# Four-layer graph attention network over 4096 nodes with a dense fallback

A Trainium2 kernel in raw Bass, and a series of changes to it. Each change is traced through the code, then its result is given.

A first phase finds each node's neighbours, ranks the nodes by degree and writes a sorted payload; flags computed on the chip choose between the sparse code and a dense fallback. Each sparse layer walks 32 tiles of 128 nodes, for which GpSimd gathers neighbour rows by indirect DMA into slots of the SBUF buffer `ring`. The vector engine forms scores and weights the rows, the scalar engine does the exponentials and copies out of PSUM, and the tensor engine sums the weighted rows through an identity matmul and projects the next layer's table. Semaphores such as `scored`, `p_ok`, `weighed`, `agg`, `x_new`, `tabbed` and `tab_out` carry per-tile counts that order the engines.

## The inputs

The reference program's inputs, by name, type and shape:

~~~text
x: float32 [4096, 256]
adj: int32 [4096, 4096]
L0_gnn_W: float32 [256, 256]
L0_gnn_a: float32 [4, 128]
L1_gnn_W: float32 [256, 256]
L1_gnn_a: float32 [512, 1]
L2_gnn_weights: float32 [4, 256, 64]
L2_gnn_biases: float32 [4, 64]
L2_gnn_phis: float32 [4, 128, 1]
L3_gnn_Wq: float32 [256, 256]
L3_gnn_bq: float32 [256]
L3_gnn_Wk: float32 [256, 256]
L3_gnn_bk: float32 [256]
L3_gnn_Wv: float32 [256, 256]
L3_gnn_bv: float32 [256]
~~~

## The kernel

This version passes the check below. Parts that the changes do not touch are left out, as marked.

~~~python
import concourse.bass as bass
from concourse import mybir
from contextlib import ExitStack
F32 = mybir.dt.float32
BF16 = mybir.dt.bfloat16
FP8 = mybir.dt.float8e4
I32 = mybir.dt.int32
I16 = mybir.dt.int16
ALU = mybir.AluOpType
ACT = mybir.ActivationFunctionType
AX = mybir.AxisListType.X
P = 128
N = 4096
D = 256
T = N // P
SLOTS = 24
EPS = 1e-5
GW = D + 8
REACH = 4900.0
DEEP = 5
PAST = 1e30
KS = (23, 14, 13, 12, 12, 11, 11, 10, 10, 10, 9, 9, 9, 9, 8, 8, 8, 8, 8, 7, 7, 7, 7, 6, 6, 6, 6, 5, 5, 5, 4, 3)
DOWN = tuple(range(T))
MIXED = (5, 6, 7, 8, 31, 28, 0, 11, 17, 29, 24, 10, 4, 9, 26, 18, 1, 3, 16, 14, 21, 13, 30, 2, 20, 12, 19, 27, 15, 25, 22, 23)
PAY = 2 * D + 8 + SLOTS
FLOATS = 30100
SPARED = 3
LATE = 4
SOON = 1 + P * (T - LATE)
EARLY = ((), (6,) * 4, (6,) * 4, (5,) * 4)
class Layer:
    def __init__(self, n, heads, slope, big, order):
        self.n, self.heads, self.slope, self.big, self.order = n, heads, slope, big, order
        self.hd = D // heads
        self.row = (D + 5, D + 2 + SLOTS // 2, D + 8, 2 * D)[n]
        self.slot = max(self.row, D + 8) if n < 3 else self.row
        self.at, self.after = [], []
LAYERS = [Layer(0, 4, 0.2, 1e30, DOWN), Layer(1, 1, 0.01, 9e15, DOWN), Layer(2, 4, 0.2, 1e9, DOWN),
# ... lines 39 to 50 left out
lay_ring()
def wide(ap, axis, n):
    a = ap.unsqueeze(axis)
    shape = list(a.shape)
    shape[axis] = n
    return a.to_broadcast(shape)
class Steps:
    def __init__(self, sem):
        self.sem, self.n = sem, 0
    def up(self):
        self.n += 1
        return self.n
# ... lines 63 to 85 left out
LOADS = (3, 3, 5, 6)
class Dense:
    def __init__(self, nc, ctx, own, io):
        self.io = io
        sem = lambda n: ctx.enter_context(nc.semaphore("g_" + n))
        self.load, self.store, self.made = sem("load"), sem("store"), sem("made")
        self.w_load, self.v_load = sem("w_load"), sem("v_load")
        self.vec, self.act, self.mat = sem("vec"), sem("act"), sem("mat")
        sb = lambda n, s, d=F32: own.enter_context(nc.sbuf_tensor("d_" + n, s, d))
        dr = lambda n, s: nc.dram_tensor("d_" + n, s, F32).ap()
        self.c16 = sb("c", [P, N])
        self.a16 = sb("a", [P, N])
        self.mk = sb("mk", [P, N])
        self.adj = sb("adj", [P, N], I32)
        self.srow = sb("srow", [P, N])
        self.cols = sb("cols", [P, N])
        self.v = sb("v", [P, T, D])
        self.kt = sb("kt", [P, 2, N])
        self.ident = sb("ident", [P, P])
        self.one = sb("one", [1, P])
        self.rowid = sb("rowid", [P, 1])
        self.rows_ = sb("rows", [P, T])
        self.wx = sb("wx", [P, 2, 3 * D])
        self.bx = sb("bx", [1, 3 * D])
        self.ab = sb("ab", [P, 2, D])
        self.x = sb("x", [P, D])
        self.h = sb("h", [P, D])
        self.hT = sb("hT", [P, 2, P])
        self.pr = sb("pr", [P, 3 * D])
        self.qT = sb("qT", [P, 2, P])
        self.y = sb("y", [P, D])
        self.st = sb("st", [P, 16])
        self.s = sb("s", [P, 4])
        self.xd = [io["x"]] + [dr(f"x{n}", [N, D]) for n in range(1, 4)] + [io["out"]]
        self.vd, self.hd = dr("vd", [N, D]), dr("hd", [N, D])
        self.sid, self.sjd = dr("sid", [N, 4]), dr("sjd", [4, N])
        self.qd, self.kd = dr("qd", [P, 2, N]), dr("kd", [P, 2, N])
        self.rd = dr("rd", [P, T])
    def parts(self, L):
        cols = 3 * D if L.n == 3 else D + 2 * L.heads
        return [(0, min(cols, 512), 1)] + ([(512, cols, 2)] if cols > 512 else [])
    def weight_steps(self, L):
        return 0 if L.n == 3 else (8 if L.n == 2 else 4)
    def project_steps(self, L):
        v = 6 + 1 + len(self.parts(L)) + (2 if L.n == 3 else 0)
        p = 1 + len(self.parts(L)) + (2 if L.n == 3 else 0)
        return v, p, {0: 3, 1: 4, 2: 3, 3: 3}[L.n]
    def mask_steps(self, L):
        return 9 if L.n == 3 else (3 if L.n == 2 else 2)
    def head_steps(self, L):
        return (8 if L.n == 3 else 3) + 2 + 8 + 2, (8 if L.n == 3 else 0) + 8 + 1
    def head_loads(self, L):
        return 0 if L.n == 3 else 1
    def attend_steps(self, L):
        v, p = self.head_steps(L)
        return (self.mask_steps(L) + 4 * v * (L.heads // 4) + (v if L.heads == 1 else 0) + self.end_steps(L),
                (8 if L.n == 3 else 0) + L.heads * p, L.heads + (1 if L.n == 0 else 0),
                1 + (1 if L.n in (2, 3) else 0) + (1 if L.n < 3 else 0) + L.heads * self.head_loads(L) + 1
                + (1 if L.n == 1 else 0))
    def end_steps(self, L):
        return {0: 3, 1: 2, 2: 1, 3: 1}[L.n]
# ... lines 147 to 156 left out
    def scalar(self, e):
# ... lines 158 to 163 left out
        for L in LAYERS:
# ... lines 165 to 168 left out
            with e.Fori(0, T) as i:
# ... lines 170 to 178 left out
                else:
                    H = L.heads
# ... lines 181 to 414 left out
class Sparse:
    def __init__(self, nc, ctx, io, ps):
        self.io, self.ps = io, ps
        sem = lambda n: ctx.enter_context(nc.semaphore("s_" + n))
# ... lines 419 to 445 left out
        dr = lambda n, s, d=F32: nc.dram_tensor("s_" + n, s, d).ap()
# ... lines 447 to 450 left out
        def sb(n, s, d=F32, c=ctx):
            return c.enter_context(nc.sbuf_tensor("s_" + n, s, d))
# ... lines 453 to 477 left out
        with ExitStack() as own:
# ... lines 479 to 489 left out
            self.over = s2("over", [P, 9, 8])
    def bank(self, b, a=0, n=512):
        return self.ps[:, 512 * b + a:512 * b + a + n]
    def rows(self, L, n):
        t = L.order[n]
        return self.ring[:, L.at[n]:L.at[n] + (KS[t] + 1) * L.slot].rearrange("p (k w) -> p k w", w=L.slot)
    def query(self, n):
        L = LAYERS[3]
        a = L.at[n] + (KS[L.order[n]] + 1) * L.slot
        return self.ring[:, a:a + D]
    def asked_for(self, n):
        return self.bank(4 if n % 2 == 0 else 6, 0, D)
    def total_y(self, n):
        return self.bank(2 + n % 2, 0, D)
    def landed(self, L, n):
        every = lambda M, c: sum(KS[M.order[m]] for m in range(c) if m % 8 == n % 8)
        return 16 * (sum(every(M, T) for M in LAYERS[0:L.n]) + every(L, n + 1))
    def own_landed(self, L, n):
        return 16 * ((4 * L.n + n // 8 + 1) if L.n < 3 else 12 + 2 * (n // 8 + 1))
    def units(self, l, n):
        return 16 + T * (l - 1) + n
    def norms(self, l, n):
        return 8 + T * (l - 1) + n
    def stored(self, l, n):
        return 128 * (l - 1) + (16 if l < 3 else 32) * (n // 4 + 1)
    def scores(self, L, n):
        k, H = KS[L.order[n]] + 1, L.heads
        part = lambda a: a[:, 0:k * H].rearrange("p (k h) -> p k h", h=H)
        return part(self.sc[:, n % 2, :]), part(self.bank(n % 2, 0, 96))
    def project_bank(self, n):
        return 7 if n % 2 == 0 else 5
    def sp_dma(self, e, out, src, sem):
        e.dma_start(out, src, allow_slow_non_contiguous=True).then_inc(sem, 16)
    def sp_weights(self, e, L):
        ab = self.tmp[:, 0, :].rearrange("p (s n) -> p s n", s=2)
        for out, src in weight_loads(L, self.io, self.wx, self.bx, ab):
            self.sp_dma(e, out, src, self.w_in)
    def sp_look(self, e):
# ... lines 528 to 552 left out
        self.sp_dma(e, self.flag_d, self.flag_i(), self.flag)
    def flag_i(self):
        return self.flag_t[0:1, :]
    def sp_sorted(self, e):
        pay = self.pay_d.rearrange("(t p) d -> p t d", p=P)
        e.wait_ge(self.sent, 16 * T)
        e.wait_ge(self.tab0_out, 16 * 16)
        e.wait_ge(self.rank_out, 16)
        for g in range(4):
            self.sp_dma(e, self.vals[:, 8 * g:8 * g + 8, :], pay[:, 8 * g:8 * g + 8, 2 * D + 8:PAY], self.vals_in[g])
        self.sp_own(e, LAYERS[0], 0)
        for g in range(8):
            self.sp_dma(e, self.xs[:, 4 * g:4 * g + 4, :], pay[:, 4 * g:4 * g + 4, 0:D], self.xs_in[g])
            if g % 2 == 1:
                self.sp_own(e, LAYERS[0], g // 2 + 1)
        e.wait_ge(self.lists, 1)
        self.sp_dma(e, self.tab_d[1][1:N + 1, :].rearrange("(t p) d -> p t d", p=P)[:, :, D + 2:D + 2 + SLOTS // 2],
                    self.lst16[:].rearrange("p t s -> p (t s)").bitcast(F32).rearrange("p (t s) -> p t s", t=T),
                    self.lists_out)
    def sp_own(self, e, L, n):
# ... lines 573 to 576 left out
        if L.after[n]:
            e.wait_ge(self.agg, L.after[n])
        if L.n:
            e.wait_ge(self.tab_out[t % 4], self.stored(L.n, t))
# ... lines 581 to 587 left out
    def sp_layer(self, e, L):
# ... lines 589 to 596 left out
        if L.n == 2:
            e.wait_ge(self.sym_ok, 1)
            self.sp_dma(e, self.sym_d, self.sym_i(), self.sym)
            e.wait_ge(self.bs_ok, 1)
# ... lines 601 to 605 left out
    def gp_look(self, e):
        ident, incl = self.ident, self.incl[:].rearrange("p d t -> p (d t)")
        e.memset(ident[:], 0.0).then_inc(self.made)
        e.wait_ge(self.made, 1)
        e.affine_select(out=ident[:], in_=ident[:], compare_op=ALU.not_equal, fill=1.0, base=0, pattern=[[-1, P]],
                        channel_multiplier=1).then_inc(self.made)
        e.memset(self.ones[:], 1.0).then_inc(self.made)
        e.iota(self.bits_f[:], [[-16, 8]], base=135, channel_multiplier=1,
               allow_small_or_imprecise_dtypes=True).then_inc(self.made)
        e.memset(self.wrow_f[:], 0.0).then_inc(self.made)
        bits = self.bits_f[:]
# ... lines 617 to 622 left out
        e.iota(self.wrow_f[:, :, 0:8], [[8, T], [1, 8]], base=0, channel_multiplier=0,
               allow_small_or_imprecise_dtypes=True).then_inc(self.made)
        e.memset(incl[:, 0:P], 0.0).then_inc(self.made)
        e.wait_ge(self.made, 9)
# ... lines 627 to 629 left out
        e.wait_ge(self.made, 11)
        e.memset(self.past[0:1, D:D + 4], -PAST).then_inc(self.made)
        e.memset(self.past[0:1, D + 4:D + 5], 0.0).then_inc(self.made)
        e.iota(self.small[:, 0, :], [[P, T]], base=1, channel_multiplier=1,
               allow_small_or_imprecise_dtypes=True).then_inc(self.ruled)
        e.iota(self.ramp[:], [[-1, SLOTS], [0, T]], base=SLOTS, channel_multiplier=0,
               allow_small_or_imprecise_dtypes=True).then_inc(self.ruled)
        e.memset(self.eps[:], EPS).then_inc(self.ruled)
        for room in sorted(set(KS)):
            degrees = [d for d in range(1, SLOTS) if sum(k >= d for k in KS) == sum(k >= room for k in KS)]
            a, b = SLOTS - 1 - degrees[-1], SLOTS - degrees[0]
            e.memset(self.most[:, a:b], float(P * sum(k >= room for k in KS))).then_inc(self.ruled)
    def gp_send(self, e):
        e.wait_ge(self.ranked, 2)
        for t in range(T):
            if t % 4 == 0:
                e.wait_ge(self.picked, t // 4 + 1)
                e.wait_ge(self.tabbed, t + 4)
            e.indirect_dma_start(self.pay_d, bass.IndirectOffsetOnAxis(ap=self.rank_i[:, t:t + 1], axis=0),
                                 self.pay[:, t, :], None).then_inc(self.sent, 16)
    def gp_gather(self, e, L, n, a, b):
        t = L.order[n]
        g = self.rows(L, n)
        early = b < KS[t]
        if L.n == 0:
            e.wait_ge(self.listed, t // 8 + 1)
        if a == 0 and L.after[n]:
            e.wait_ge(self.agg, L.after[n])
        table = self.tab_d[L.n][0:SOON, :] if early else self.tab_d[L.n]
        for k in range(a, b):
            e.indirect_dma_start(g[:, k, 0:L.row], None, table,
                                 bass.IndirectOffsetOnAxis(ap=self.idx[:, t, k:k + 1], axis=0)).then_inc(self.gat[n % 8], 16)
    def gp_home(self, e, n):
        t = LAYERS[3].order[n]
        e.wait_ge(self.x_new, 3 * T + n + 1)
        e.indirect_dma_start(self.io["out"], bass.IndirectOffsetOnAxis(ap=self.home[:, t:t + 1], axis=0),
                             self.xs[:, t, :], None).then_inc(self.out, 16)
    def gp_layer(self, e, L):
        soon = len(EARLY[L.n])
        if L.n == 0:
            e.wait_ge(self.tab0_out, 16 * 16)
            e.wait_ge(self.rank_out, 16)
            e.wait_ge(self.past_out, 16 * 4)
        else:
# ... lines 674 to 677 left out
            for n in range(soon):
                if L.n == 1:
                    e.wait_ge(self.sorted, n + 1)
                self.gp_gather(e, L, n, 0, EARLY[L.n][n])
            for j in range(4):
                e.wait_ge(self.tab_out[j], self.stored(L.n, T - 4 + j))
            if L.n == 1:
                e.wait_ge(self.sorted, T)
        for n in range(T):
            self.gp_gather(e, L, n, EARLY[L.n][n] if n < soon else 0, KS[L.order[n]])
# ... lines 688 to 693 left out
    def act_look(self, e):
        e.wait_ge(self.made, 3)
        e.activation(self.onesb[:], self.ones[:], ACT.Copy).then_inc(self.copied)
        e.wait_ge(self.shifted_w, 1)
        e.activation(self.bits[:, 0:8], self.bits_i[:].bitcast(F32), ACT.Copy).then_inc(self.copied)
        e.activation(self.bits[:, 8:9], self.ones[:, 0:1], ACT.Copy).then_inc(self.copied)
        e.wait_ge(self.made, 8)
        e.activation(self.wrow[:], self.wrow_f[:].rearrange("p r w -> p (r w)"), ACT.Copy).then_inc(self.copied)
# ... lines 702 to 731 left out
    def act_keys(self, e, s):
        words = self.ps[:, 0:2048].rearrange("p (j n) -> p j n", j=4)[:, :, 0:9 * T].rearrange("p j (r w) -> p j r w", w=9)
        e.wait_ge(self.piled, 4 * s + 4)
        if s >= 2:
            e.wait_ge(self.worded, s - 1)
        e.activation(self.piles[:, s % 2], words[:, :, :, 8], ACT.Copy).then_inc(self.keyed)
        e.activation(self.keys[:, s % 2].rearrange("p j (r w) -> p j r w", w=8), words[:, :, :, 0:8],
                     ACT.Copy).then_inc(self.keyed)
    def act_hidden2(self, e, m):
        st = self.st4
        e.wait_ge(self.normed, m // 2 + 1)
        e.wait_ge(self.turned, m)
        for j in range(2):
            t = 2 * m + j
            e.activation(self.hb[:, j, :], self.pay[:, t, 0:D], ACT.Relu, bias=st[:, 44 + t % 4:45 + t % 4],
                         scale=st[:, 40 + t % 4:41 + t % 4]).then_inc(self.hidden)
    def act_turned2(self, e, m):
        e.wait_ge(self.turned, m + 1)
        e.wait_ge(self.projected, 2 * m)
        e.activation(self.hT[:].rearrange("p j k m -> p (j k m)"), self.bank(6), ACT.Copy).then_inc(self.hT_ok)
    def act_rows2(self, e, m):
        for t in (2 * m, 2 * m + 1):
            e.wait_ge(self.projected, t + 1)
            e.activation(self.pay[:, t, D:2 * D + 8], self.bank(7, 0, D + 8), ACT.Copy).then_inc(self.tabbed)
        e.wait_ge(self.tabbed, 2 * m + 2)
        e.dma_start(self.tab_d[0][0:N, :].rearrange("(t p) d -> p t d", p=P)[:, 2 * m:2 * m + 2, 0:D + 4],
                    self.pay[:, 2 * m:2 * m + 2, D:2 * D + 4], allow_slow_non_contiguous=True).then_inc(self.tab0_out, 16)
    def act_scale(self, e, l, n):
        st, a = self.stat[:, 16 * (n % 2):16 * (n % 2) + 16], self.as_
        e.wait_ge(self.var_ok, self.norms(l, n) + 1)
        e.activation(st[:, 8:9], st[:, 7:8], ACT.Ln, bias=self.eps[:]).then_inc(self.a)
        e.wait_ge(self.a, a.up())
        e.activation(st[:, 10:11], st[:, 8:9], ACT.Exp, scale=-0.5).then_inc(self.a)
        e.wait_ge(self.a, a.up())
        e.activation(st[:, 11:12], st[:, 12:13], ACT.Copy, scale=st[:, 10:11]).then_inc(self.a)
        e.wait_ge(self.a, a.up())
    def act_hidden(self, e, l, n):
        st = self.stat[:, 16 * (n % 2):16 * (n % 2) + 16]
        self.act_scale(e, l, n)
        if l == 1:
            if n >= 4:
                e.wait_ge(self.tab_out[n % 4], self.stored(1, n - 4))
            h = self.tb[:, n % 4, 0:D]
        else:
            e.wait_ge(self.turned, self.units(l, n) - 1)
            h = self.hb[:, n % 2, :]
        e.activation(h, self.xs[:, n, :], ACT.Relu, bias=st[:, 11:12], scale=st[:, 10:11]).then_inc(self.hidden)
    def act_turned(self, e, l, n):
        j = n % 2
        e.wait_ge(self.turned, self.units(l, n) + 1)
        e.wait_ge(self.projected, T * l + n - 1)
        if l == 3 and n > 1:
            e.wait_ge(self.q_proj, n - 1)
        e.activation(self.hT[:, j].rearrange("p k m -> p (k m)"), self.bank(6, 0, D), ACT.Copy).then_inc(self.hT_ok)
    def act_row(self, e, l, n):
        L = LAYERS[l]
        H = L.heads
        tb, o = self.tb[:, n % 4, :], self.bank(self.project_bank(n))
        rows, kept = slice(P * n, P * n + P), slice(P * n + 1, P * n + P + 1)
        e.wait_ge(self.projected, T * l + n + 1)
        if l > 1:
            e.wait_ge(self.tab_out[n % 4], self.stored(l, n - 4) if n >= 4 else self.stored(l - 1, 28 + n))
        if l == 1:
            e.activation(tb[:, D:D + 2], o[:, D:D + 2], ACT.Copy).then_inc(self.tabbed)
        elif l == 2:
            e.activation(tb[:, 0:D + 2 * H], o[:, 0:D + 2 * H], ACT.Copy).then_inc(self.tabbed)
        else:
            e.wait_ge(self.q_proj, n + 1)
            e.activation(tb[:, 2 * D:3 * D], self.bank(4, 0, D), ACT.Copy, scale=-0.125)
            e.activation(tb[:, 0:2 * D], o, ACT.Copy).then_inc(self.tabbed)
        e.wait_ge(self.tabbed, T * l + n + 1)
        if l < 3:
            e.dma_start(self.tab_d[l][kept, 0:D + 2 * H], tb[:, 0:D + 2 * H],
                        allow_slow_non_contiguous=True).then_inc(self.tab_out[n % 4], 16)
        else:
            e.dma_start(self.tab_d[3][kept, :], tb[:, 0:2 * D],
                        allow_slow_non_contiguous=True).then_inc(self.tab_out[n % 4], 16)
            e.dma_start(self.q_d[rows, :], tb[:, 2 * D:3 * D],
                        allow_slow_non_contiguous=True).then_inc(self.tab_out[n % 4], 16)
    def act_exp(self, e, L, n):
        s, p = self.scores(L, n)
        j = n % 2
        e.wait_ge(self.scored, T * L.n + n + 1)
        for h in range(L.heads):
            m = e.activation(p[:, :, h], s[:, :, h], ACT.Exp, bias=self.least[:, j, h:h + 1], scale=-1.0,
                             accum_out=self.total[:, j, h:h + 1])
        m.then_inc(self.p_ok)
    def act_below(self, e, n):
        em = self.em[:, n % 2, :]
        e.wait_ge(self.agg, n + 1)
        e.activation(em, self.total_y(n), ACT.Relu, scale=-1.0).then_inc(self.ex_in)
        e.wait_ge(self.ex_in, n + 1)
        e.activation(em, em, ACT.Exp, scale=-1.0).then_inc(self.ex_out)
    def act_asked(self, e, n):
        L = LAYERS[3]
        e.wait_ge(self.own_in[n % 8], self.own_landed(L, n))
        if n > 1:
            e.wait_ge(self.scored, 3 * T + n - 1)
        e.activation(self.asked_for(n), self.query(n), ACT.Copy).then_inc(self.asked)
    def act_spare(self, e, n):
        L = LAYERS[3]
        g, p = self.rows(L, n), self.few[:, n % 2]
        e.wait_ge(self.spare_ok, n + 1)
        for k in range(SPARED):
            for h in range(4):
                v = g[:, k, D + 64 * h:D + 64 * h + 64]
                m = e.activation(v, v, ACT.Copy, scale=p[:, k, h:h + 1])
        m.then_inc(self.spared)
    def act_layer(self, e, L):
        l = L.n + 1
        e.preload_act_table_set("natural_log_exp_and_others")
        if l == 1:
            e.wait_ge(self.ruled, 3 + len(set(KS)))
        if l == 4:
            self.act_asked(e, 0)
            self.act_asked(e, 1)
        for n in range(T):
            self.act_exp(e, L, n)
            if l == 4:
                if n + 2 < T:
                    self.act_asked(e, n + 2)
                if n:
                    self.act_spare(e, n - 1)
                continue
            if n > 1:
                self.act_row(e, l, n - 2)
            if n:
                if l == 1:
                    self.act_below(e, n - 1)
                self.act_hidden(e, l, n - 1)
                self.act_turned(e, l, n - 1)
        if l == 1:
            self.act_below(e, T - 1)
        if l < 4:
            self.act_hidden(e, l, T - 1)
            self.act_row(e, l, T - 2)
            self.act_turned(e, l, T - 1)
            self.act_row(e, l, T - 1)
        else:
            self.act_spare(e, T - 1)
    def vec_weights(self, e, L):
        wx, bx, tmp, vs, H = self.wx, self.bx, self.tmp, self.vs, L.heads
        e.wait_ge(self.w_in, 16 * sum(LOADS[0:L.n + 1]))
        if L.n == 3:
            b = bx[0:1, 0:3 * D]
# ... lines 877 to 902 left out
    def bias_part(self, n):
        return self.tmp[0:1, n, 0:384].bitcast(BF16)
    def vec_stats(self, e, l, n):
        vs, st = self.vs, self.stat[:, 16 * (n % 2):16 * (n % 2) + 16]
        e.bn_stats(st[:, 0:6], self.xs[:, n, :]).then_inc(self.v)
        e.wait_ge(self.v, vs.up())
        e.wait_ge(self.hidden, T * l + n - 1)
        e.bn_aggr(st[:, 6:8], st[:, 0:6]).then_inc(self.v)
        e.wait_ge(self.v, vs.up())
        e.tensor_scalar(st[:, 12:13], st[:, 6:7], -1.0, None, ALU.mult).then_inc(self.var_ok)
# ... lines 913 to 931 left out
    def vec_norm4(self, e, s):
# ... lines 933 to 943 left out
        e.wait_ge(self.v, vs.n)
        e.tensor_scalar(st[:, 32:36], mv[:, :, 1], EPS, None, ALU.add).then_inc(self.var_ok)
        e.wait_ge(self.rooted, s + 1)
        e.reciprocal(st[:, 40:44], st[:, 36:40]).then_inc(self.v)
        e.wait_ge(self.v, vs.up())
        e.scalar_tensor_tensor(st[:, 44:48], mv[:, :, 0], -1.0, st[:, 40:44], ALU.mult, ALU.mult).then_inc(self.normed)
    def vec_largest(self, e, to, values):
        vs, at = self.vs, [0] * 4
        for step in range(5):
            for j in range(4):
# ... lines 954 to 956 left out
                if step % 2 == 0:
                    e.max(to[:, j, a:a + 8], values[:, j, :]).then_inc(self.v)
                else:
                    e.match_replace(values[:, j, :], to[:, j, a - 4:a + 4], values[:, j, :], 0.0).then_inc(self.v)
                at[j] = vs.up()
        e.wait_ge(self.v, vs.n)
    def vec_degrees(self, e, s):
        e.wait_ge(self.keyed, 2 * s + 1)
        e.tensor_reduce(self.deg[:, 4 * s:4 * s + 4], self.piles[:, s % 2], AX, ALU.add).then_inc(self.v)
        e.wait_ge(self.v, self.vs.up())
    def vec_words(self, e, s):
        e.wait_ge(self.keyed, 2 * s + 2)
        self.vec_largest(e, self.w24, self.keys[:, s % 2])
        if s < 7:
            e.tensor_reduce(self.deg[:, 4 * s:4 * s + 4], self.piles[:, s % 2], AX, ALU.add).then_inc(self.worded)
            if s == 6:
                e.wait_ge(self.worded, 7)
    def vec_rank(self, e):
        vs = self.vs
        flat = lambda a: a.rearrange("p d t -> p (d t)")
        incl, hot, ones = self.incl[:], self.hot[:], SLOTS * T
        every, before = self.ps[:, 0:ones], self.ps[:, 1024:1024 + ones]
        e.wait_ge(self.ruled, 3 + len(set(KS)))
        e.tensor_tensor(hot, self.ramp[:], wide(self.deg[:], 1, SLOTS), ALU.is_equal).then_inc(self.hot_ok)
        e.wait_ge(self.placed, 1)
        e.tensor_tensor_scan(flat(incl), every, flat(hot), 0.0, ALU.add, ALU.max).then_inc(self.v)
        e.wait_ge(self.v, vs.up())
        e.tensor_tensor(self.fits[:], incl[:, 0:SLOTS - 1, T - 1], self.most[:], ALU.is_le).then_inc(self.v)
        e.wait_ge(self.v, vs.up())
        e.tensor_tensor(flat(incl), flat(incl), before, ALU.add).then_inc(self.v)
# ... lines 987 to 992 left out
        e.wait_ge(self.ranked, 2)
        e.tensor_scalar(self.rank_f[:], self.rank_f[:], -1.0, float(N), ALU.mult, ALU.add).then_inc(self.ranked)
    def vec_decode(self, e, s):
        vs = self.vs
        K = self.w24[:].rearrange("p j n -> p (j n)")
# ... lines 998 to 1002 left out
        e.wait_ge(self.v, vs.up())
        e.tensor_scalar(wi, wi, 255, None, ALU.bitwise_and).then_inc(self.v)
        e.wait_ge(self.v, vs.up())
        e.tensor_copy(wf, wi).then_inc(self.v)
# ... lines 1007 to 1079 left out
    def vec_lists(self, e):
        vs = self.vs
        for g in range(4):
            part = slice(8 * g, 8 * g + 8)
            vals, gap = self.vals[:, part, :], self.gap[:, part, :]
            e.wait_ge(self.vals_in[g], 16)
            e.tensor_scalar(gap, vals, 0.0, float(N + 1), ALU.is_equal, ALU.mult).then_inc(self.v)
            e.wait_ge(self.v, vs.up())
            e.scalar_tensor_tensor(self.idx[:, part, :], gap, -1.0, vals, ALU.add, ALU.add).then_inc(self.listed)
        e.tensor_copy(self.lst16[:], self.vals[:]).then_inc(self.lists)
        e.tensor_scalar(self.home[:], self.vals[:, :, SLOTS - 1], -1.0, None, ALU.add).then_inc(self.v)
        vs.up()
        e.memset(self.over[:], 0.0).then_inc(self.v)
        vs.up()
        e.memset(self.hits[:], 0.0).then_inc(self.v)
        e.wait_ge(self.v, vs.up())
    def vec_scores(self, e, L, n):
# ... lines 1097 to 1099 left out
        e.wait_ge(self.own_in[n % 8], self.own_landed(L, n))
        e.wait_ge(self.gat[n % 8], self.landed(L, n))
        e.scalar_tensor_tensor(s, g[:, :, D:D + H], -1.0, wide(mine, 1, k + 1), ALU.mult, ALU.subtract).then_inc(self.v)
        e.wait_ge(self.v, vs.up())
        e.scalar_tensor_tensor(s, s, L.slope, s, ALU.mult, ALU.min).then_inc(self.v)
        e.wait_ge(self.v, vs.up())
        e.tensor_reduce(self.least[:, j, 0:H], s.rearrange("p k h -> p h k"), AX, ALU.min).then_inc(self.scored)
    def vec_dots(self, e, n):
        vs, L, j = self.vs, LAYERS[3], n % 2
# ... lines 1109 to 1112 left out
        e.wait_ge(self.asked, n + 1)
        e.wait_ge(self.gat[n % 8], self.landed(L, n))
        e.tensor_tensor(keys, keys, wide(self.asked_for(n), 1, k + 1), ALU.mult).then_inc(self.v)
        e.wait_ge(self.v, vs.up())
# ... lines 1117 to 1119 left out
        e.wait_ge(self.v, vs.up())
        e.tensor_reduce(self.least[:, j, :], s.rearrange("p k h -> p h k"), AX, ALU.min).then_inc(self.scored)
    def normals(self, L, n):
        return T * {0: 0, 2: 1, 3: 2}[L.n] + n + 1
    def vec_normal(self, e, L, n):
        vs, H, k, j = self.vs, L.heads, KS[L.order[n]], n % 2
        p, total = self.scores(L, n)[1], self.total[:, j, 0:H]
        e.wait_ge(self.p_ok, T * L.n + n + 1)
        e.reciprocal(total, total).then_inc(self.v)
        e.wait_ge(self.v, vs.up())
        if L.n == 3:
            a = SPARED
            e.tensor_tensor(self.few[:, j], p[:, 0:a], wide(total, 1, a), ALU.mult).then_inc(self.spare_ok)
            e.tensor_tensor(p[:, a:], p[:, a:], wide(total, 1, k + 1 - a), ALU.mult).then_inc(self.normal)
        elif L.n != 1:
            e.tensor_tensor(p, p, wide(total, 1, k + 1), ALU.mult).then_inc(self.normal)
    def vec_places(self, e, n):
        vs, k = self.vs, KS[n]
        m = -(-k // 8) * 8
        found, values, to = self.place[:], self.hits[:, n, 0:m], self.met_at[:, 0:k]
        e.tensor_copy(self.hits[:, n, 0:k], self.rows(LAYERS[0], n)[:, 0:k, D + 4]).then_inc(self.v)
        e.wait_ge(self.v, vs.up())
        for a in range(0, m, 8):
            if a:
                e.match_replace(values, found[:, a - 8:a], values, 0.0).then_inc(self.v)
                e.wait_ge(self.v, vs.up())
            e.max(found[:, a:a + 8], values).then_inc(self.v)
            e.wait_ge(self.v, vs.up())
        e.tensor_scalar(to, found[:, 0:k], 0.0, float(N + 1), ALU.is_gt, ALU.mult).then_inc(self.v)
        e.wait_ge(self.v, vs.up())
        c = self.soonest(n)
        if c:
            e.tensor_tensor(to, to, found[:, 0:k], ALU.subtract).then_inc(self.v)
            e.wait_ge(self.v, vs.up())
            e.tensor_scalar(self.over[:, n, 0:c], to[:, 0:c], float(SOON - 1), 0.0, ALU.subtract, ALU.max).then_inc(self.v)
            e.wait_ge(self.v, vs.up())
            e.tensor_scalar(to[:, 0:c], to[:, 0:c], float(SOON - 1), None, ALU.min).then_inc(self.v)
            e.wait_ge(self.v, vs.up())
            e.tensor_copy(self.idx[:, n, 0:k], to).then_inc(self.sorted)
        else:
            e.tensor_tensor(self.idx[:, n, 0:k], to, found[:, 0:k], ALU.subtract).then_inc(self.sorted)
    def soonest(self, t):
        return max([EARLY[L.n][L.order.index(t)] for L in LAYERS[1:] if L.order.index(t) < len(EARLY[L.n])] + [0])
    def vec_mutual(self, e, n):
        vs = self.vs
        k = KS[n]
        theirs = self.rows(LAYERS[1], n)[:, 0:k, D + 2:D + 2 + SLOTS // 2].bitcast(I16)
        met = self.met[:, 0:k, :]
        e.tensor_scalar(met, theirs, self.vals[:, n, SLOTS - 1:SLOTS], None, ALU.is_equal).then_inc(self.v)
        e.wait_ge(self.v, vs.up())
        e.tensor_reduce(self.hits[:, n, 0:k], met, AX, ALU.add).then_inc(self.v)
        vs.up()
    def sym_i(self):
        return self.missed[0:1, 1:2].bitcast(I32)
    def vec_symmetric(self, e):
        vs, hits, gap = self.vs, self.hits[:], self.gap[:]
        e.tensor_scalar(gap, self.vals[:], 0.0, None, ALU.is_gt).then_inc(self.v)
        e.wait_ge(self.v, vs.up())
        e.memset(gap[:, :, SLOTS - 1:SLOTS], 0.0).then_inc(self.v)
        e.wait_ge(self.v, vs.up())
        e.scalar_tensor_tensor(hits, hits, -1.0, gap, ALU.add, ALU.mult).then_inc(self.v)
        e.wait_ge(self.v, vs.up())
        e.reduce_sum(self.missed[:, 2:3], hits.rearrange("p t s -> p (t s)"), AX).then_inc(self.v)
        vs.up()
        e.reduce_sum(self.missed[:, 3:4], self.over[:].rearrange("p t s -> p (t s)"), AX).then_inc(self.v)
        e.wait_ge(self.v, vs.up())
        e.tensor_tensor(self.missed[:, 0:1], self.missed[:, 2:3], self.missed[:, 3:4], ALU.subtract).then_inc(self.missed_ok)
        e.tensor_scalar(gap, self.vals[:], 0.0, PAST, ALU.is_equal, ALU.mult).then_inc(self.v)
        vs.up()
        e.wait_ge(self.met_sum, 1)
        e.tensor_scalar(self.sym_i(), self.bank(4, 0, 1)[0:1, :], 0.0, None, ALU.is_equal).then_inc(self.sym_ok)
    def pieces(self, L, n):
        a, b = SPARED if L.n == 3 else 0, KS[L.order[n]] + 1
        c = (a + b + 1) // 2
        return [(a, c), (c, b)] if c < b else [(a, b)]
    def vec_weigh(self, e, L, n):
        H, v0 = L.heads, D if L.n == 3 else 0
        p, parts = self.scores(L, n)[1], self.pieces(L, n)
        if L.n == 1:
            e.wait_ge(self.p_ok, T + n + 1)
        else:
            e.wait_ge(self.normal, self.normals(L, n))
        for a, b in parts:
            g = self.rows(L, n)[:, a:b, v0:v0 + D].rearrange("p k (h d) -> p k h d", h=H)
            e.tensor_tensor(g, g, wide(p[:, a:b], 3, L.hd), ALU.mult).then_inc(self.weighed, 2 // len(parts))
    def vec_finish(self, e, L, n):
        vs, t = self.vs, L.order[n]
        x, y = self.xs[:, t, :], self.total_y(n)
        e.wait_ge(self.agg, T * L.n + n + 1)
        if L.n == 0:
            e.wait_ge(self.xs_in[t // 4], 16)
            e.wait_ge(self.ex_out, n + 1)
            e.scalar_tensor_tensor(x, y, 0.0, x, ALU.max, ALU.add).then_inc(self.v)
            e.wait_ge(self.v, vs.up())
            e.scalar_tensor_tensor(x, self.em[:, n % 2, :], -1.0, x, ALU.add, ALU.add).then_inc(self.x_new)
        elif L.n == 1:
            e.scalar_tensor_tensor(x, y, self.total[:, n % 2, 0:1], x, ALU.mult, ALU.add).then_inc(self.x_new)
        else:
            e.tensor_tensor(x, x, y, ALU.add).then_inc(self.x_new)
        e.wait_ge(self.x_new, T * L.n + n + 1)
    def vec_apart(self, e, n):
        x = self.xs[:, n, :]
        e.wait_ge(self.tabbed, T + n + 1)
        e.tensor_tensor(x, x, self.bank(self.project_bank(n), 0, D), ALU.add).then_inc(self.hw_ok)
    def vec_layer(self, e, L):
        l = L.n + 1
        if L.n == 0:
            self.vec_lists(e)
        if L.n == 1:
            e.wait_ge(self.hw_ok, T)
        if L.n == 2:
            self.vec_symmetric(e)
        if L.n == 3:
            self.vec_last(e, L)
            return
        self.vec_weights(e, LAYERS[l])
        for n in range(T):
            self.vec_scores(e, L, n)
            if L.n == 0:
                self.vec_places(e, n)
            if L.n == 1:
                self.vec_mutual(e, n)
            if n:
                self.vec_finish(e, L, n - 1)
                self.vec_stats(e, l, n - 1)
            self.vec_normal(e, L, n)
            self.vec_weigh(e, L, n)
            if L.n == 0 and n > 1:
                self.vec_apart(e, n - 2)
        self.vec_finish(e, L, T - 1)
        self.vec_stats(e, l, T - 1)
        if L.n == 0:
            self.vec_apart(e, T - 2)
            self.vec_apart(e, T - 1)
    def vec_last(self, e, L):
# ... lines 1255 to 1265 left out
    def pe_look(self, e):
# ... lines 1267 to 1300 left out
        e.matmul(self.bank(4, 0, 1)[0:1, :], self.stat[:, 63:64], self.ones[:, 0:1], start=True,
                 stop=True).then_inc(self.votes)
    def pe_hidden2(self, e, m):
        e.wait_ge(self.hidden, 2 * m + 2)
        e.wait_ge(self.hT_ok, m)
        for j in range(2):
            for k in range(2):
                x = e.transpose(self.bank(6, D * j + P * k, P), self.hb[:, j, P * k:P * k + P], self.ident[:])
        x.then_inc(self.turned)
    def pe_project2(self, e, m):
        cols = D + 8
        e.wait_ge(self.hT_ok, m + 1)
        e.wait_ge(self.w_ok, 1)
        for t in (2 * m, 2 * m + 1):
            e.wait_ge(self.tabbed, t)
            for k in range(2):
                x = e.matmul(self.bank(7, 0, cols), self.hT[:, t % 2, k, :], self.wx[:, k, 0:cols], start=(k == 0),
                             stop=(k == 1))
            x.then_inc(self.projected)
    def pe_hidden(self, e, l, n):
        j = n % 2
        h = self.tb[:, n % 4, 0:D] if l == 1 else self.hb[:, j, :]
        e.wait_ge(self.hidden, T * l + n + 1)
        e.wait_ge(self.hT_ok, self.units(l, n))
        for k in range(2):
            x = e.transpose(self.bank(6, P * k, P), h[:, P * k:P * k + P], self.ident[:])
        x.then_inc(self.turned)
    def pe_project(self, e, l, n):
        j, cols = n % 2, D + 2 * LAYERS[l].heads
        o = self.bank(self.project_bank(n))
        if n == 0:
            if l == 3:
                e.wait_ge(self.bs_in, 32)
            else:
                e.wait_ge(self.w_ok, l + 1)
        e.wait_ge(self.hT_ok, self.units(l, n) + 1)
        e.wait_ge(self.tabbed, max(T, T * l + n - 1))
        if l == 1 and n > 1:
            e.wait_ge(self.hw_ok, n - 1)
        if l == 2 and n == 0:
            e.wait_ge(self.hw_ok, T)
        if l == 3:
            for k in range(2):
                e.matmul(o, self.hT[:, j, k, :], self.wx[:, k, D:3 * D], start=(k == 0), stop=False)
            e.matmul(o, self.onesb[0:3, :], self.bs[:, D:3 * D], start=False, stop=True).then_inc(self.projected)
            q = self.bank(4, 0, D)
            e.wait_ge(self.tabbed, T * l + n)
            for k in range(2):
                e.matmul(q, self.hT[:, j, k, :], self.wx[:, k, 0:D], start=(k == 0), stop=False)
            e.matmul(q, self.onesb[0:3, :], self.bs[:, 0:D], start=False, stop=True).then_inc(self.q_proj)
            return
        for k in range(2):
            x = e.matmul(o[:, 0:cols], self.hT[:, j, k, :], self.wx[:, k, 0:cols], start=(k == 0), stop=(k == 1 and l == 1))
        if l == 2:
            x = e.matmul(o[:, 0:cols], self.ones[0:1, :], self.bx[0:1, 0:cols], start=False, stop=True)
        x.then_inc(self.projected)
    def pe_sum(self, e, L, n):
        g, y, g0 = self.rows(L, n), self.total_y(n), T * L.n + n
        v0, b = D if L.n == 3 else 0, KS[L.order[n]] + 1
        parts = self.pieces(L, n)
        if g0 > 1:
            e.wait_ge(self.x_new, g0 - 1)
        for i, (a, c) in enumerate(parts):
            e.wait_ge(self.weighed, 2 * g0 + (i + 1) * (2 // len(parts)))
            for k in range(a, c):
                x = e.matmul(y, self.ident[:], g[:, k, v0:v0 + D], start=(k == parts[0][0]), stop=(k == b - 1 and L.n < 3))
            if i == 0 and n and L.n < 3:
                self.pe_hidden(e, L.n + 1, n - 1)
        if L.n == 3:
            e.wait_ge(self.spared, n + 1)
            for k in range(SPARED):
                x = e.matmul(y, self.ident[:], g[:, k, v0:v0 + D], start=False, stop=(k == SPARED - 1))
        x.then_inc(self.agg)
    def pe_layer(self, e, L):
        l = L.n + 1
        if L.n == 2:
            e.wait_ge(self.missed_ok, 1)
            e.matmul(self.bank(4, 0, 1)[0:1, :], self.missed[:, 0:1], self.ones[:, 0:1], start=True,
                     stop=True).then_inc(self.met_sum)
            e.wait_ge(self.sym_ok, 1)
        for n in range(T):
            self.pe_sum(e, L, n)
            if n and l < 4:
                self.pe_project(e, l, n - 1)
        if l < 4:
            self.pe_hidden(e, l, T - 1)
            self.pe_project(e, l, T - 1)
def program(nc, x, adj, W0, a0, W1, a1, weights, biases, phis, Wq, bq, Wk, bk, Wv, bv, out):
    io = dict(x=x, adj=adj, W0=W0, a0=a0, W1=W1, a1=a1, weights=weights, biases=biases, phis=phis,
              Wq=Wq, bq=bq, Wk=Wk, bk=bk, Wv=Wv, bv=bv, out=out)
    with ExitStack() as ctx:
        ps = ctx.enter_context(nc.psum_tensor("ps", [P, 4096], F32))
# ... lines 1393 to 1395 left out
        halt = ctx.enter_context(nc.semaphore("halt"))
# ... lines 1397 to 1399 left out
        def chosen(e, sem, flag):
            e.wait_ge(sem, 16)
            return e.value_load(flag, min_val=0, max_val=1)
        @block.sync
        def _(e):
            s.sp_look(e)
            with e.If(chosen(e, s.flag, s.flag_d)):
                for L in LAYERS[0:3]:
                    s.sp_layer(e, L)
                with e.If(chosen(e, s.sym, s.sym_d)):
                    s.sp_layer(e, L3)
# ... lines 1411 to 1483 left out
_INS = ["x", "adj", "L0_gnn_W", "L0_gnn_a", "L1_gnn_W", "L1_gnn_a", "L2_gnn_weights", "L2_gnn_biases", "L2_gnn_phis",
        "L3_gnn_Wq", "L3_gnn_bq", "L3_gnn_Wk", "L3_gnn_bk", "L3_gnn_Wv", "L3_gnn_bv"]
def kernel(**inputs):
# ... lines 1487 to 1492 left out
    for name in _INS:
        a = _np.ascontiguousarray(inputs[name])
        arrays[f"in_{name}_dram"] = a
        args.append(nc.dram_tensor(f"in_{name}_dram", a.shape, _mybir.dt.from_np(a.dtype), kind="ExternalInput").ap())
    args.append(nc.dram_tensor("out_0_dram", (4096, 256), _mybir.dt.float32, kind="ExternalOutput").ap())
# ... lines 1498 to 1501 left out
~~~

## The check

Each version is built for the chip and then run in the instruction-level simulator with its race detector on. The run must end, and the outputs must be finite and agree with the reference within bounds. A version can fail by a data race (a PSUM bank conflict among them), a semaphore race, a deadlock, NaN or inf, wrong values, a read of memory that it has not written, or a refusal by the build. The simulator fills memory that was never written with NaN and refuses most reads of bytes that still belong to an earlier tile.

## Change 1, to the kernel above

~~~diff
--- before.py
+++ after.py
@@ -28,6 +28,11 @@
 LATE = 4
 SOON = 1 + P * (T - LATE)
 EARLY = ((), (6,) * 4, (6,) * 4, (5,) * 4)
+def reach(t, k):
+    return P if t or k < 16 else (64 if k == 16 else 32)
+BOUNDS = [(d, min(P * sum(k >= d for k in KS[1:]) + reach(0, d - 1), P * sum(k >= d for k in KS))) for d in range(1, SLOTS)]
+CAPS = [(c, [d for d, m in BOUNDS if m == c]) for c in sorted(set(m for d, m in BOUNDS))]
+RULES = 3 + len(CAPS)
 class Layer:
     def __init__(self, n, heads, slope, big, order):
         self.n, self.heads, self.slope, self.big, self.order = n, heads, slope, big, order
@@ -635,10 +640,9 @@
         e.iota(self.ramp[:], [[-1, SLOTS], [0, T]], base=SLOTS, channel_multiplier=0,
                allow_small_or_imprecise_dtypes=True).then_inc(self.ruled)
         e.memset(self.eps[:], EPS).then_inc(self.ruled)
-        for room in sorted(set(KS)):
-            degrees = [d for d in range(1, SLOTS) if sum(k >= d for k in KS) == sum(k >= room for k in KS)]
+        for cap, degrees in CAPS:
             a, b = SLOTS - 1 - degrees[-1], SLOTS - degrees[0]
-            e.memset(self.most[:, a:b], float(P * sum(k >= room for k in KS))).then_inc(self.ruled)
+            e.memset(self.most[:, a:b], float(cap)).then_inc(self.ruled)
     def gp_send(self, e):
         e.wait_ge(self.ranked, 2)
         for t in range(T):
@@ -657,8 +661,9 @@
             e.wait_ge(self.agg, L.after[n])
         table = self.tab_d[L.n][0:SOON, :] if early else self.tab_d[L.n]
         for k in range(a, b):
-            e.indirect_dma_start(g[:, k, 0:L.row], None, table,
-                                 bass.IndirectOffsetOnAxis(ap=self.idx[:, t, k:k + 1], axis=0)).then_inc(self.gat[n % 8], 16)
+            r = reach(t, k) if L.n < 3 else P
+            e.indirect_dma_start(g[0:r, k, 0:L.row], None, table,
+                                 bass.IndirectOffsetOnAxis(ap=self.idx[0:r, t, k:k + 1], axis=0)).then_inc(self.gat[n % 8], 16)
     def gp_home(self, e, n):
         t = LAYERS[3].order[n]
         e.wait_ge(self.x_new, 3 * T + n + 1)
@@ -841,7 +846,7 @@
         l = L.n + 1
         e.preload_act_table_set("natural_log_exp_and_others")
         if l == 1:
-            e.wait_ge(self.ruled, 3 + len(set(KS)))
+            e.wait_ge(self.ruled, RULES)
         if l == 4:
             self.act_asked(e, 0)
             self.act_asked(e, 1)
@@ -976,7 +981,7 @@
         flat = lambda a: a.rearrange("p d t -> p (d t)")
         incl, hot, ones = self.incl[:], self.hot[:], SLOTS * T
         every, before = self.ps[:, 0:ones], self.ps[:, 1024:1024 + ones]
-        e.wait_ge(self.ruled, 3 + len(set(KS)))
+        e.wait_ge(self.ruled, RULES)
         e.tensor_tensor(hot, self.ramp[:], wide(self.deg[:], 1, SLOTS), ALU.is_equal).then_inc(self.hot_ok)
         e.wait_ge(self.placed, 1)
         e.tensor_tensor_scan(flat(incl), every, flat(hot), 0.0, ALU.add, ALU.max).then_inc(self.v)
@@ -1133,6 +1138,15 @@
             e.tensor_tensor(p[:, a:], p[:, a:], wide(total, 1, k + 1 - a), ALU.mult).then_inc(self.normal)
         elif L.n != 1:
             e.tensor_tensor(p, p, wide(total, 1, k + 1), ALU.mult).then_inc(self.normal)
+    def vec_clear(self, e, L):
+        g, vs = self.rows(L, 0), self.vs
+        if L.after[0]:
+            e.wait_ge(self.agg, L.after[0])
+        for r, k in ((64, 16), (32, 17)):
+            e.memset(g[r:2 * r, k:KS[0], 0:L.row], 0.0).then_inc(self.v)
+            e.wait_ge(self.v, vs.up())
+            e.memset(g[r:2 * r, k:KS[0], D:D + 4], -PAST).then_inc(self.v)
+            e.wait_ge(self.v, vs.up())
     def vec_places(self, e, n):
         vs, k = self.vs, KS[n]
         m = -(-k // 8) * 8
@@ -1225,6 +1239,8 @@
         l = L.n + 1
         if L.n == 0:
             self.vec_lists(e)
+        if L.n < 3:
+            self.vec_clear(e, L)
         if L.n == 1:
             e.wait_ge(self.hw_ok, T)
         if L.n == 2:
~~~

The change gathers columns 16 and up of tile 0 on fewer partitions in the first three layers, tightens `most` to match, and adds `vec_clear`, called after `vec_lists`, to fill the ungathered cells. Two things are to be checked: whether the waits in `vec_lists` order `vec_clear`'s first writes behind earlier users of those `ring` bytes, and whether the filled cells act as padding in every layer.

`vec_lists` waits for `vals_in[g]` at 16 for all four groups. `sp_sorted` issues those loads after `sent` at 512 and `tab0_out` at 256, the totals of `gp_send` and `act_rows2`, so the reads of `pay` are over when `vec_clear` follows. Tile 0's gathers may start at `listed` 1, but column 16 now reaches partitions 0 to 63 and columns 17 to 22 partitions 0 to 31. The memsets take 64 to 127 from column 16 and 32 to 63 from column 17, so no cell is written by both a gather and a memset. Later layers wait for `agg` at `L.after[0]`, as `gp_gather` does.

`CAPS` bounds degree 17 upward to 64 nodes and 18 upward to 32, so ranked nodes keep no neighbour in a filled cell. There `-PAST` gives a score near 1e30, still 1e28 after the smallest slope, and `act_exp` with `scale=-1.0` yields 0. In layer 0 `vec_places` reads 0.0 at `D + 4` and makes index 0, below every `kept` row. The hits that layer 1 forms for empty slots are masked by `gap` in `vec_symmetric`. The fill is padding throughout.

Verdict: it passes the check.

Result: the version passed the check.

## Change 2, on top of change 1

~~~diff
--- before.py
+++ after.py
@@ -851,6 +851,8 @@
             self.act_asked(e, 0)
             self.act_asked(e, 1)
         for n in range(T):
+            if n and l == 1:
+                self.act_below(e, n - 1)
             self.act_exp(e, L, n)
             if l == 4:
                 if n + 2 < T:
~~~

The change adds a call of `act_below` for the previous tile ahead of `act_exp` in the first layer's scalar loop. Two things are to be checked: whether `ex_in` and `ex_out` still count each tile so that their waits order the accesses to `em`, and whether the `agg` wait now ahead of `act_exp` can always be met.

`act_below` adds one to `ex_in` with its Relu and one to `ex_out` with its Exp, and its wait `e.wait_ge(self.ex_in, n + 1)` counts one call per tile. The call further down the loop remains, so iteration 1 runs `act_below(0)` on both sides of `act_exp(1)`. The first call writes `em[:, 0, :]` by Relu, waits for `ex_in` 1, and rewrites it by Exp. `act_exp(1)` waits for `scored` 2, which `vec_scores(1)` raises ahead of the `ex_out` wait in `vec_finish(0)`. The second call waits for `agg` 1, already met, and its Relu writes `em[:, 0, :]` with no wait covering the first Exp's write. That is the race. Beyond it, the second `ex_in` wait passes at once, and `vec_finish(0)`, released by `ex_out` 1, can read words being rewritten.

The added `agg` wait asks for `n` in iteration `n`. `pe_sum` of tile `n - 1` needs `act_exp(n - 1)` through `weighed`, and its inner `pe_hidden` needs `act_hidden` of tile `n - 2`; both were issued one iteration earlier. That wait can be met.

Verdict: it fails with a data race.

Result: the version failed with a data race.

~~~text
RaceCondition: Single-core race (core 0)
WRITE(s_em) without proper synchronization with prior op WRITE(s_em) which is Activation instruction #165, but this WRITE is only synchronized with Activation instructions through #164.
Prior Instruction I-4794 : ACT Activation wait:S[s_ex_in]>=1 out=[dt.float32@s_em_set:[[512, 128], [1, 256]]] in=[dt.float32@s_em_set:[[512, 128], [1, 256]], 0, -1, 0] func=ActivationFunctionType.Exp  update:S[s_ex_out]++1
Current Instruction I-4801 : ACT Activation wait:S[s_agg]>=1 out=[dt.float32@s_em_set:[[512, 128], [1, 256]]] in=[dt.float32@ps_set+1024:[[4096, 128], [1, 256]], 0, -1, 0] func=ActivationFunctionType.Relu  update:S[s_ex_in]++1
~~~

## Change 3, on top of change 1

~~~diff
--- before.py
+++ after.py
@@ -661,9 +661,8 @@
             e.wait_ge(self.agg, L.after[n])
         table = self.tab_d[L.n][0:SOON, :] if early else self.tab_d[L.n]
         for k in range(a, b):
-            r = reach(t, k) if L.n < 3 else P
-            e.indirect_dma_start(g[0:r, k, 0:L.row], None, table,
-                                 bass.IndirectOffsetOnAxis(ap=self.idx[0:r, t, k:k + 1], axis=0)).then_inc(self.gat[n % 8], 16)
+            e.indirect_dma_start(g[:, k, 0:L.row], None, table,
+                                 bass.IndirectOffsetOnAxis(ap=self.idx[:, t, k:k + 1], axis=0)).then_inc(self.gat[n % 8], 16)
     def gp_home(self, e, n):
         t = LAYERS[3].order[n]
         e.wait_ge(self.x_new, 3 * T + n + 1)
@@ -846,7 +845,7 @@
         l = L.n + 1
         e.preload_act_table_set("natural_log_exp_and_others")
         if l == 1:
-            e.wait_ge(self.ruled, RULES)
+            e.wait_ge(self.ruled, 3 + len(set(KS)))
         if l == 4:
             self.act_asked(e, 0)
             self.act_asked(e, 1)
~~~

The change makes `gp_gather` fetch all 128 partitions of every column again and returns the `ruled` wait in `act_layer` to `3 + len(set(KS))`, keeping `vec_clear` and `CAPS`. Two things are to be checked: whether the `ruled` count awaited in `act_layer` covers the write of `eps`, and whether `vec_clear`'s memsets and the gathers are ordered wherever they write the same `ring` bytes.

`gp_look` raises `ruled` by two iotas, then `e.memset(self.eps[:], EPS)`, then one memset per entry of `CAPS`. There are 15 caps, 13 multiples of 128 plus 64 and 32, so the total is 18, and `3 + len(set(KS))` is 16. By the Trainium skill's GpSimd page each core takes instructions in turn and completion needs all eight, so 16 includes the third increment and `eps` is written.

`gp_gather` for tile 0 in layer 0 waits for `listed` at 1, raised by the first group in `vec_lists`. Ten more vector instructions follow before `vec_clear`: two for each of three groups, the writes of `lst16` and `home`, and the memsets of `over` and `hits`. The gather of column 16 now writes `g[:, k, 0:L.row]`, partitions 64 to 127 included, and `vec_clear` zeroes `g[64:128, 16:23]`. `listed` 1 does not cover that memset, and `vec_clear` waits on `agg` and `v`, not `gat`. The two writes race. Both are meant to leave padding with `-PAST` in the score words, but the check refuses unordered writes whatever they hold.

Verdict: it fails with a data race.

Result: the version failed with a data race.

~~~text
RaceCondition: Single-core race (core 0)
WRITE(s_ring) without proper synchronization with prior op WRITE(s_ring) which is DVE instruction #656, but this WRITE is only synchronized with DVE instructions through #645. The current op is SDMA packets on SWDGE queue 0 (qPoolDynamic) engines 0,1,2,3,4,5,6,7,8,9,10,11,12,13,14,15 (#48 on engine 0).
Prior Instruction I-9735 : DVE Memset wait:S[s_v]>=612 out=[dt.float32@s_ring_set+1930624:[[30100, 64], [264, 7], [1, 261]]] mode=Const constant=0  update:S[s_v]++1
[cut]
~~~
